# A change to a kernel

A Trainium2 kernel in raw Bass. Each change is traced through the code before it is run; then its result is given, and at the end why.

## The kernel

This version passes the check below. Parts that the changes do not touch are left out, as marked.

~~~python
from contextlib import ExitStack
import concourse.bass as bass
from concourse import mybir
ALU = mybir.AluOpType
ACT = mybir.ActivationFunctionType
F32 = mybir.dt.float32
F32R = mybir.dt.float32r
BF16 = mybir.dt.bfloat16
F16 = mybir.dt.float16
U8 = mybir.dt.uint8
I32 = mybir.dt.int32
AX_X = mybir.AxisListType.X
P = 128
N = 3125
E = 50000
H = 256
NT = -(-N // P)
NP = NT * P
LAST = N - (NT - 1) * P
BLK = 448
NB = -(-N // BLK)
LD = NB * BLK
JH = H // P
NG = 7
NCH = 392
GRP = NCH // NG
NE = -(-E // P)
ROWS_E = E // P
LAST_E = E - ROWS_E * P
NBAT = NCH // 8
KS = 416
NPASS = KS // 8
KQ = KS // 2
PAT = 17152
assert GRP * NG == NCH and NBAT * 8 == NCH and NPASS * 8 == KS and (NCH * P + NT * (P - 1)) // P <= KS
BN_EPS = 1e-5
SPARE = NP * LD
TINY = 1e-20
HEADS = 4
OC = H // HEADS
# ... lines 41 to 44 left out
RING = 6
# ... lines 46 to 53 left out
LG = 5
# ... lines 55 to 59 left out
FRONT_BANKS = (0, 4, 5, 6, 7)
SORT_G = EARLY + -(-NBAT // 3)
LEFT = (GRP - SORT_G) * NG
# ... lines 63 to 74 stand in the diff
assert MID_W == PAIR_0 * 2 * NG and GRP % 2 == 0
class Signal:
    def __init__(self, sem):
        self.sem, self.n, self.extra = sem, 0, 0
    def on(self, ins, by=1):
        ins.then_inc(self.sem, by)
        self.n += by
        return self.n + self.extra
def wait(eng, sem, value):
    if isinstance(value, int) and value <= 0:
        return
    eng.wait_ge(sem, value)
# ... lines 87 to 130 left out
def gnn_kernel(nc, x, src, dst, edge_weight, edge_rep, W1, g1, b1, W2a, g2a, b2a, W2b, g2b, b2b,
# ... lines 132 to 145 left out
    with ExitStack() as ctx:
        def sb(name, shape, dt=F32):
            return ctx.enter_context(nc.sbuf_tensor(name, shape, dt))
        def sem(name):
            return ctx.enter_context(nc.semaphore(name))
# ... lines 151 to 157 stand in the diff
        tab_x = nc.dram_tensor("tab_x", (NP, XE), F32).ap()
        tab_l = nc.dram_tensor("tab_l", (NP, HEADS), F32).ap()
        counts_rows = counts[0:SPARE].rearrange("(r c) o -> r (c o)", c=LD)
        weights_rows = weights[0:SPARE].rearrange("(r c) o -> r (c o)", c=LD)
        W_ = NT * H
        reg_at = -(-nc.sbuf_base // 32) * 32
        reg = sb("reg", [P, 6 * W_])
        def rounded(name, at, n):
            return nc.alloc_sbuf_tensor_at(name, [P, n], F32R, offset=reg_at + 4 * at)
        def typed(name, at, n, dt):
            return nc.alloc_sbuf_tensor_at(name, [P, n], dt, offset=at)
        def view(at, *dims):
            n = 1
            for d in dims:
                n *= d
            v = reg[:, at:at + n]
            if len(dims) == 1:
                return v
            if len(dims) == 2:
                return v.rearrange("p (a b) -> p a b", a=dims[0])
            return v.rearrange("p (a b c) -> p a b c", a=dims[0], b=dims[1])
        RA, RB, RC, RD, RE, RF = (k * W_ for k in range(6))
        x_nat = view(RA, NT, H)
        g_nat = view(RB, NT, H)
# ... lines 182 to 186 left out
        zeros = ring_t[:, 0:BLK]
# ... lines 188 to 209 left out
        en, en_odd = view(RD, NT, H), view(RB, NT, H)
        F0 = RE
        unit_at = F0
        unit_hot = [typed(f"unit_hot{k}", reg_at + 4 * unit_at + 2 * k * 8 * P, 8 * P, BF16) for k in range(2)]
        at = F0 + 8 * P
        hot_s = [typed(f"hot_s{k}", reg_at + 4 * at + 2 * k * BLK, KS, BF16) for k in range(8)]; at += 4 * BLK
        hot_l = [typed(f"hot_l{k}", reg_at + 4 * at + 4 * k * P, 2 * P, BF16) for k in range(8)]; at += 8 * P
        lane, slot = view(at, NCH), view(at + NCH, NCH); at += 2 * NCH
        int_a, int_b = view(at, NCH).bitcast(I32), view(at + NCH, NCH).bitcast(I32); at += 2 * NCH
        mean_row = view(at, H); at += H
# ... lines 220 to 243 stand in the diff
        rows_at = (tuple(RF + DR + k * UW for k in range(ROWS)),) * 4 + (
            (RF + LD, RF + LD + UW, RD + ROWS * UW, RD + (ROWS + 1) * UW),)
        assert DR + ROWS * UW <= W_ and LD + 2 * UW <= W_ and (ROWS + 2) * UW <= W_
        supT, x0T, dinv_row = view(RD, JH, NP), view(RE, JH, NP), view(RF, DR)
        gT2 = view(RF, JH, NP)
# ... lines 249 to 275 left out
        t_hi, t_nlo, t_w, t_cell, t_c, t_wc, vals_c, pay1 = [table(k) for k in range(8)]
        dist = [dist0, pay1[:, 0:P]]
        cw4 = typed("cw4", wts_at + 4 * 8 * NCH, 4 * NCH, BF16)[:, :].rearrange("p (c f) -> p c f", f=4)
        assert 10 * NCH <= CONV
        ix_w = wts[:, CONV:CONV + NCH].bitcast(I32)
        vals_w = wts[:, CONV + NCH:CONV + 2 * NCH]
        ix_c = wts[:, CONV + 2 * NCH:CONV + 3 * NCH].bitcast(I32)
# ... lines 283 to 288 stand in the diff
        after_p = sb("after_p", [P, P])
        steps = sb("steps", [P, KS], F16)
        absg, nb_row = sb("absg", [P, H]), sb("nb_row", [P, H])
        tile_ix = sb("tile_ix", [P, KS], I32)
        consts = sb("consts", [P, 16])
        my_row, spare, k_col, t_col, neg_a = (
            consts[:, 0:1], consts[:, 1:1 + NG], consts[:, 8:12], consts[:, 12:16], sb("neg_a", [P, JH]))
# ... lines 296 to 304 left out
        sc = sb("sc", [P, 4, NT])
        dinv = sb("dinv", [P, NT])
# ... lines 307 to 309 left out
        el = sb("el", [P, NT, HEADS])
        al = sb("al", [P, NT, HEADS])
        am = sb("am", [P, 2, NT])
        cnt = am[:, 1, :]
# ... lines 314 to 322 stand in the diff
        memset_done, consts_ready, raw_ready, x_loaded, er_loaded, w_loaded, w1_loaded = names(
            "memset_done", "consts_ready", "raw_ready", "x_loaded", "er_loaded", "w_loaded", "w1_loaded")
        g_loaded, w1_signed, zeroed_c, zeroed_w, conv_loaded = names(
            "g_loaded", "w1_signed", "zeroed_c", "zeroed_w", "conv_loaded")
# ... lines 327 to 329 left out
        centred, tables_stored, cells_ready_cp, cells_stored, raw_cvt = names(
            "centred", "tables_stored", "cells_ready_cp", "cells_stored", "raw_cvt")
        totals_ready, scanned, tables_ready = names("totals_ready", "scanned", "tables_ready")
        hot_ready, sorted_n, low_ready, dist_ready, hw_ready, deg_done = names(
# ... lines 334 to 336 left out
        pair_loaded = [sem(f"pair_loaded{k}") for k in range(2)]
        pair_tested, pair_tot, pair_ready = names("pair_tested", "pair_tot", "pair_ready")
        r_loaded = [sem(f"r_loaded{k}") for k in range(2)]
        count_added, weight_added, pool_go = names("count_added", "weight_added", "pool_go")
        tile_col, tile_row, tile_ready = names("tile_col", "tile_row", "tile_ready")
        s_low_ready, s_ix_ready, low_T, low_copied, low_stored = names(
# ... lines 343 to 352 stand in the diff
        ring_used, att_sig, att_mul = sem("ring_used"), sem("att_sig"), sem("att_mul")
        rows_high, rows_low = sem("rows_high"), sem("rows_low")
        lhs_in, lhs_high, lhs_low = sem("lhs_in"), sem("lhs_high"), sem("lhs_low")
        bnn_var, bnn_std, bnn_scale, bnn_relu = sem("bnn_var"), sem("bnn_std"), sem("bnn_scale"), sem("bnn_relu")
        sup_tail = sem("sup_tail")
        gat_w_ready, xt_stored, gi_ready, gat_loaded, l_stored, x_plus = names(
            "gat_w_ready", "xt_stored", "gi_ready", "gat_loaded", "l_stored", "x_plus")
        edge_l = [sem(f"edge_l{s}") for s in range(NSPLIT)]
        edge_x = [sem(f"edge_x{s}") for s in range(NSPLIT)]
        gi_cleared = sem("gi_cleared")
        exp_in, exp_out = sem("exp_in"), sem("exp_out")
        late_rows, xi_ready, xj_ready, out_t, stored = names("late_rows", "xi_ready", "xj_ready", "out_t", "stored")
        tail0, x_added = sem("tail0"), sem("x_added")
        def nat(d, rows=NP):
            return d[0:(NT - 1) * P].rearrange("(t p) c -> p t c", p=P)
# ... lines 368 to 373 left out
        def bcast(v, n):
            return v.unsqueeze(2).to_broadcast([v.shape[0], v.shape[1], n])
        def empty_bank(eng, g, also=()):
            eng.wait_ge(filled, g + 1)
# ... lines 378 to 383 stand in the diff
        def unit(q):
            return q // PU, q % PU // GU, q % GU // 2, q % 2
# ... lines 386 to 395 left out
        def lhs_split(pi, part):
            return lhs_r[lhs_at[pi][part]][:, :].rearrange("p (t c) -> p t c", c=H)
# ... lines 398 to 403 left out
        def high_rows(q):
# ... lines 405 to 415 left out
            else:
                nc.scalar.activation(high, ring[q % RING][:, 0:w], ACT.Identity,
                                     scale=dinv[:, t:t + 1]).then_inc(rows_high, 1)
        def low_rows(q):
            pi, _, t, _ = unit(q)
            w = unit_width(q)
            rows, high, low = ring[q % RING][:, 0:w], rows_split(pi, q)[:, 0:w].bitcast(F32), low_part(q)[:, 0:w]
# ... lines 423 to 426 left out
            else:
                nc.vector.scalar_tensor_tensor(low, rows, dinv[:, t:t + 1], high, ALU.mult,
                                               ALU.subtract).then_inc(rows_low, 1)
# ... lines 430 to 438 left out
        def _(sp):
            sp.wait_ge(memset_done, 1)
            full = 3 * P * P
            for raw, dram in ((raw_dst, dst), (raw_src, src), (raw_w, edge_weight)):
                sp.dma_start(raw[:, 0:3, :], dram[0:full].rearrange("(b p e) -> p b e", p=P, e=P)).then_inc(raw_ready, 16)
                sp.dma_start(raw[0:ROWS_E - 3 * P, 3, :], dram[full:ROWS_E * P].rearrange("(p e) -> p e", e=P)).then_inc(raw_ready, 16)
# ... lines 445 to 455 stand in the diff
                    sp.dma_start(rows[t * P:(t + 1) * P].rearrange("r (a b) -> r a b", a=NB), wide).then_inc(zeroed, 16)
                sp.dma_start(flat[SPARE:SPARE + n * P].rearrange("(a p) o -> p (a o)", p=P), zeros[:, 0:n]).then_inc(zeroed, 16)
            sp.wait_ge(low_copied, 1)
            sp.dma_start(low_rows_d[0:3 * P].rearrange("(b p) e -> p b e", p=P),
                         low_sb[:, 0:3 * P].rearrange("p (b e) -> p b e", e=P)).then_inc(low_stored, 16)
            sp.dma_start(low_rows_d[3 * P:KS], low_sb[4 * P - KS:P, 3 * P:4 * P]).then_inc(low_stored, 16)
            sp.wait_ge(low_stored, 32)
            def load_cells(g):
                sp.wait_ge(same_ready, cells_free(g))
                k, _ = cells_slot(g)
                sp.dma_start(cells_b[k], cells[g * NG:(g + 1) * NG].rearrange("a e -> (a e)").unsqueeze(0).to_broadcast([P, NG * P])).then_inc(r_loaded[k], 16)
            def load_low(i):
                if i >= 2:
                    sp.wait_ge(oT_ready, i - 1)
                sp.dma_start(dr[i % 2][:, :], low_rows_d[8 * i:8 * i + 8].rearrange("a e -> (a e)").unsqueeze(0).to_broadcast([P, 8 * P])).then_inc(dr_loaded[i % 2], 16)
            def store_z(s):
# ... lines 472 to 478 stand in the diff
                if i + 2 < NPASS:
                    load_low(i + 2)
                store_z(2 * i)
                store_z(2 * i + 1)
                for q in range(4 * i, 4 * i + 4):
                    if TESTED.get(q, GRP) + 2 < GRP:
# ... lines 485 to 491 stand in the diff
                sp.dma_start(cells_b[i % 2], cells[g * NG:(g + 1) * NG].rearrange("a e -> (a e)").unsqueeze(0).to_broadcast([P, NG * P])).then_inc(pair_loaded[i % 2], 16)
            sp.wait_ge(same_ready, NG * GRP)
# ... lines 494 to 501 stand in the diff
            def load_unit(q):
                pi, gi, t, h = unit(q)
# ... lines 504 to 509 left out
            def stream(pi):
                if pi == 1:
                    sp.wait_ge(weight_added, 16 * NE)
# ... lines 513 to 560 left out
        def _(pool):
# ... lines 562 to 575 left out
            def add_count(k):
                if k % NG == 0:
                    pool.wait_ge(cells_ready, k // NG + 1)
                    wait(pool, count_added, 16 * k)
# ... lines 580 to 582 left out
            def add_weight(k):
                if k < MID_W and k % NG == 0:
                    pool.wait_ge(cells_ready, k // NG + 1)
                    wait(pool, weight_added, 16 * k)
# ... lines 587 to 590 left out
                    pool.sem_inc(pool_go, 1)
                pool.indirect_dma_start(weights, bass.IndirectOffsetOnAxis(ap=ix_w[:, k:k + 1], axis=0),
# ... lines 593 to 599 stand in the diff
            done_c = done_w = 0
            def add_counts(n):
                nonlocal done_c
                for k in range(done_c, min(NE, done_c + n)):
                    add_count(k)
                done_c = min(NE, done_c + n)
            def add_weights(n):
# ... lines 607 to 609 left out
                done_w = min(NE, done_w + n)
            pool.wait_ge(zeroed_c, 16 * (NT + 1))
            add_counts(W_FROM)
            pool.wait_ge(zeroed_w, 16 * (NT + 1))
            while done_c < C_FIRST:
# ... lines 615 to 626 stand in the diff
                add_counts(NG)
                add_weights(W_MID[k % len(W_MID)])
            assert done_w == MID_W
            add_weights(NE)
            pool.memset(i_src[:, :], N).then_inc(gi_cleared, 1)
            pool.memset(i_dst[:, :], N).then_inc(gi_cleared, 1)
            pool.wait_ge(gi_cleared, 2)
            full = (NT - 1) * P
            for ix, dram in ((i_src, src), (i_dst, dst)):
                pool.dma_start(ix[:, 0:NT - 1], dram[0:full].rearrange("(t p) -> p t", p=P)).then_inc(gi_ready, 16)
                pool.dma_start(ix[0:LAST, NT - 1:NT], dram[full:N].unsqueeze(1)).then_inc(gi_ready, 16)
            pool.wait_ge(gi_ready, 64)
            pool.wait_ge(l_stored, 16)
            for s in range(NSPLIT):
                for t in range(s * LG, (s + 1) * LG):
                    pool.indirect_dma_start(el[:, t, :], None, tab_l,
                                            bass.IndirectOffsetOnAxis(ap=i_src[:, t:t + 1], axis=0)).then_inc(edge_l[s], 16)
# ... lines 644 to 651 left out
        def _(act):
# ... lines 653 to 655 left out
            def layernorm(k, before=lambda q: None, stage=None, dest=None):
                def apply(q):
                    act.wait_ge(ln_scale, k * (NT // LG) + q + 1)
                    for t in range(q * LG, (q + 1) * LG):
                        act.activation(g_nat[:, t, :], x_nat[:, t, :], ACT.Relu, bias=sc[:, 3, t:t + 1],
                                       scale=sc[:, 2, t:t + 1]).then_inc(ln_out, 1)
# ... lines 662 to 707 left out
            def load_cells(g):
                wait(act, same_ready, cells_free(g))
                k, _ = cells_slot(g)
                act.dma_start(cells_b[k], cells[g * NG:(g + 1) * NG].rearrange("a e -> (a e)").unsqueeze(0).to_broadcast([P, NG * P])).then_inc(r_loaded[k], 16)
# ... lines 712 to 722 left out
            load_cells(2)
            copy_pairs("P", g_nat)
# ... lines 725 to 733 stand in the diff
                for c in range(8 * i, 8 * i + 8):
                    wait(act, sorted_n, c - 7)
                    h, u = hot_l[c % 8], unit_hot[i % 2][:, c % 8 * P:(c % 8 + 1) * P]
                    act.activation(h[:, 0:P], u, ACT.Copy, scale=pay1[:, c:c + 1])
                    act.activation(h[:, P:2 * P], u, ACT.Copy, scale=pay2[:, c:c + 1]).then_inc(lanes_ready, 1)
                if i % 3 == 0:
# ... lines 740 to 759 stand in the diff
            def high_lhs(pi, s, dest, got):
                act.wait_ge(lhs_in, lhs_step(pi, s))
                act.activation(dest, got, ACT.Copy).then_inc(lhs_high, 1)
            def high_step(pi, s):
                ts = slice(s * LG, (s + 1) * LG)
                got = en if pi == 0 else view(lhs_at[pi][1], NT, H)
# ... lines 766 to 773 left out
            for stage, dest, nj in (("h2", h2T, 2 * JH), ("h3", h3T, JH)):
                if stage == "h3":
                    act.wait_ge(filled, number["h2", (2 * JH - 1, NB - 1)] + 1)
                for j in range(nj):
# ... lines 778 to 784 left out
                    for b in range(NB):
                        act.activation(dest[:, j, b * BLK:(b + 1) * BLK], dest[:, j, b * BLK:(b + 1) * BLK], ACT.Relu,
                                       bias=sc[:, 3, j:j + 1], scale=sc[:, 2, j:j + 1]).then_inc(bnn_relu, 1)
# ... lines 788 to 791 left out
            for j in range(JH):
                for b in range(NB):
                    bank = empty_bank(act, number["x0", (j, b)])
                    emptied(act.activation(x0T[:, j, b * BLK:(b + 1) * BLK], bank[:, 0:BLK], ACT.Relu,
                                           bias=vec[:, V0["lin0_b"] + j:V0["lin0_b"] + j + 1]))
# ... lines 797 to 815 left out
            for j in range(JH):
                for b in range(NB):
                    bank = empty_bank(act, number["xi", (j, b)])
                    emptied(act.activation(xiT[:, j, b * BLK:(b + 1) * BLK], bank[:, 0:BLK], ACT.Identity,
                                           bias=vec[:, V0["ab1"] + j:V0["ab1"] + j + 1]))
            for b in range(NB):
                bank = empty_bank(act, number["a1", (b,)])
                emptied(act.activation(a1row[:, b * BLK:(b + 1) * BLK], bank[:, 0:BLK], ACT.Identity,
                                       bias=epsc[:, 1:2]))
# ... lines 825 to 841 left out
        def _(pe):
# ... lines 843 to 987 left out
            for b, o in enumerate((0, P, 2 * P, KS - P)):
                m = pe.transpose(ps[6][:, b * P:(b + 1) * P], s_low[:, o:o + P], ident[:, :])
            m.then_inc(low_T, 1)
            pe.wait_ge(tile_ready, 1)
            pe.wait_ge(low_copied, 1)
# ... lines 993 to 998 stand in the diff
                    pe.wait_ge(z_ready, q - 1)
                if q % 4 == 0:
# ... lines 1001 to 1010 stand in the diff
                pe.wait_ge(low_ready, c + 1)
                pe.matmul(deg_bank[:, 0:2 * NT], low[c % 4], hw[c // 8 % 2][:, c % 8, :], start=(c == 0), stop=(c == NCH - 1),
                          skip_group_check=True).then_inc(deg_done, 1)
# ... lines 1014 to 1037 stand in the diff
                for q in range(4 * i, 4 * i + 4):
                    wait(pe, en_added, 2 * (q - 3))
                    for k in (2 * q, 2 * q + 1):
# ... lines 1041 to 1046 stand in the diff
                for y in range(NG):
                    for k in range(NG):
                        o = (k * NG + y) * P
                        m = pe.matmul(pair_bank_w[i % 2][:, 4 * y:4 * y + 4], cross[i % 2][:, o:o + P],
                                      cw4[:, (2 * (PAIR_0 + i) + 1) * NG + k, :], start=(k == 0), stop=(k == NG - 1),
                                      skip_group_check=True)
# ... lines 1053 to 1102 left out
        def _(v):
            step = Signal(ctx.enter_context(nc.semaphore("dve_step")))
            loop_signals = [step]
            def do(ins):
                v.wait_ge(step.sem, step.on(ins))
# ... lines 1108 to 1141 left out
            def max_zero(t):
                return v.tensor_scalar(t, t, 0.0, None, ALU.max)
# ... lines 1144 to 1193 left out
            def group_cells(g):
                v.wait_ge(same_tot, g + 1)
                gs = slice(g * NG, (g + 1) * NG)
                got = tot_bank[:, 0:4 * NG].rearrange("p (k f) -> p k f", f=4)
# ... lines 1198 to 1208 left out
            for t in range(NT):
                wait(v, totals_ready, t - 1)
                v.tensor_scalar(masks[:, t % 2 * NCH:(t % 2 + 1) * NCH], t_hi, float(t), None, ALU.is_equal, ALU.add,
                                accum_out=tot[:, t:t + 1]).then_inc(totals_ready, 1)
            do(v.tensor_copy(cols_ps, cols[:, :]))
# ... lines 1214 to 1220 stand in the diff
            do(v.tensor_scalar(sign, sign, 2.0, -1.0, ALU.mult, ALU.add))
            do(v.tensor_tensor(absg[:, :], absg[:, :], sign, ALU.mult))
            v.wait_ge(w1_loaded, 16)
            v.tensor_tensor(w1[:, :, :], w1[:, :, :], sign.unsqueeze(1).to_broadcast([P, 2 * JH, H]), ALU.mult).then_inc(w1_signed, 1)
# ... lines 1225 to 1245 left out
            for t in range(NT):
# ... lines 1247 to 1251 left out
                last = v.copy_predicated(pos, mask_t, scan[t % 2])
# ... lines 1253 to 1261 left out
            def centre(k, nat_t):
                bank = empty_bank(v, number["mean", (k,)])
                v.tensor_scalar(mean_row, bank[:, 0:H], 1.0 / N, None, ALU.mult).then_inc(drained_v, 1)
                after(number["mean", (k,)])
                v.tensor_tensor(nat_t, nat_t, mean_row.unsqueeze(1).to_broadcast([P, NT, H]), ALU.subtract).then_inc(centred, 1)
                v.wait_ge(centred, k + 1)
            def one_hots(i):
                wait(v, lanes_ready, 8 * (i - 1))
                v.tensor_tensor(unit_hot[i % 2][:, :].rearrange("p (k e) -> p k e", k=8), cols_ps.unsqueeze(1).to_broadcast([P, 8, P]),
                                bcast(lane[:, 8 * i:8 * i + 8], P), ALU.is_equal).then_inc(unit_ready, 1)
                for c in range(8 * i, 8 * i + 8):
                    wait(v, sorted_n, c - 7)
# ... lines 1274 to 1279 stand in the diff
                wait(v, deg_done, 8 * (i - 1))
                cs, h = slice(8 * i, 8 * i + 8), hw[i % 2]
                do(v.tensor_tensor(h[:, :, NT:2 * NT], cols_ps[:, 0:NT].unsqueeze(1).to_broadcast([P, 8, NT]), bcast(t_hi[:, cs], NT),
                                   ALU.is_equal))
                v.tensor_tensor(h[:, :, 0:NT], h[:, :, NT:2 * NT], bcast(t_w[:, cs], NT), ALU.mult).then_inc(hw_ready, 1)
            for i in range(NBAT):
# ... lines 1286 to 1288 left out
                if i == 33:
                    v.wait_ge(q_high_ready, 1)
                    v.tensor_tensor(q_low[:, :], q_nat.rearrange("p t c -> p (t c)"), lhs_r[RB][:, :].bitcast(F32), ALU.subtract).then_inc(q_ready, 1)
# ... lines 1292 to 1297 left out
            v.wait_ge(sorted_n, NCH)
# ... lines 1299 to 1303 left out
            v.tensor_scalar(s_low, sort_bank[1][:, 0:KS], -1.0, None, ALU.add).then_inc(s_low_ready, 1)
            v.wait_ge(tile_row, 1)
            v.tensor_copy(tile_ix[0:1, :], ps[7][0:1, 0:KS]).then_inc(tile_ready, 1)
            v.wait_ge(low_T, 1)
            v.tensor_copy(low_sb[:, :], ps[6][:, :]).then_inc(low_copied, 1)
            v.wait_ge(zeroed_c, 16 * (NT + 1))
            v.wait_ge(zeroed_w, 16 * (NT + 1))
            def destination_T(i):
# ... lines 1312 to 1382 stand in the diff
                                ALU.is_equal).then_inc(hotd_ready, 1)
            def messages(i):
                v.wait_ge(z_loaded[i % 3], 16 * (i // 3 + 1))
# ... lines 1386 to 1396 stand in the diff
                    v.wait_ge(m_sum, q + 1)
                    wait(v, en_added, k - 1)
                    at_t = (en, en_odd)[k % 2][:, bass.ds(tiles[k % 8], 1), :]
# ... lines 1400 to 1405 stand in the diff
                for k in range(NG):
                    c = (2 * (PAIR_0 + i) + 1) * NG + k
# ... lines 1408 to 1410 left out
            def pair_cells(i):
# ... lines 1412 to 1414 left out
                got = pair_bank_w[i % 2][:, 0:4 * NG].rearrange("p (k f) -> p k f", f=4)
# ... lines 1416 to 1439 left out
            def edge_new(s):
                for t in range(s * LG, (s + 1) * LG):
                    last = v.scalar_tensor_tensor(en[:, t, :], nb_row[:, :], cnt[:, t:t + 1], en[:, t, :], ALU.mult, ALU.subtract)
# ... lines 1443 to 1464 left out
            for r, (stage, src_T, nj, gam, bet) in enumerate((("h2", h2T, 2 * JH, "g2a", "b2a"), ("h3", h3T, JH, "g2b", "b2b"))):
                for j in range(nj):
                    for b in range(NB):
                        v.wait_ge(drained_a, nth[number[stage, (j, b)]])
                        last = v.bn_stats(stats[:, j * NB + b, :], src_T[:, j, b * BLK:min(N, (b + 1) * BLK)])
# ... lines 1470 to 1637 left out
~~~

## The check

Each version is built for the chip and then run in the instruction-level simulator with its race detector on. The run must end, and the outputs must be finite and agree with the reference within bounds. A version can fail by a data race, a semaphore race, a deadlock, NaN or inf, wrong values, a read of memory that it has not written, or a refusal by the build. The simulator fills memory that was never written with NaN and refuses most reads of bytes that still belong to an earlier tile.

## Change 1, to the kernel above

~~~diff
--- before.py
+++ after.py
@@ -63,12 +63,14 @@
 TESTS = [range(q * LEFT // KQ, (q + 1) * LEFT // KQ) for q in range(KQ)]
 TESTED = {q: SORT_G + n // NG for q in range(KQ) for n in TESTS[q] if n % NG == NG - 1}
 assert len(TESTED) == GRP - SORT_G
-ZS, SQ = 8, 4
+ZS = 8
+ZW = 2 * H + 8
+P_PART = 7
 C_FIRST = 112
-C_PER = 1
-W_FROM, W_PER, W_MID = 42, 7, (7, 7, 4, 3, 7)
+C_EVERY = 8
+W_FROM, W_PER, W_MID = 42, 7, (4,) * 15 + (3,)
 FIRST_W = -(-max(0, C_FIRST - W_FROM) // NG) * W_PER
-LEFT_C = -(-(NE - -(-(C_FIRST + KS // 4 * C_PER) // NG) * NG) // NG)
+LEFT_C = -(-(NE - -(-(C_FIRST + KS // C_EVERY) // NG) * NG) // NG)
 MID_W = -(-FIRST_W // NG) * NG + sum(W_MID[k % len(W_MID)] for k in range(LEFT_C))
 PAIR_0 = -(-MID_W // (2 * NG))
 PAIRS = GRP // 2 - PAIR_0
@@ -151,7 +153,7 @@
         ctx.enter_context(nc.allow_non_contiguous_dma(reason="channel vectors onto partitions"))
         counts = nc.dram_tensor("counts", (SPARE + NG * P, 1), F32).ap()
         weights = nc.dram_tensor("weights", (SPARE + 2 * NG * P, 1), F32).ap()
-        tab_p = nc.dram_tensor("tab_p", (NP, H), F32).ap()
+        tab_p = nc.dram_tensor("tab_p", (NP, 2 * H), F32).ap()
         zbuf = nc.dram_tensor("zbuf", (P, KS, H), F32).ap()
         cells = nc.dram_tensor("cells", (NCH, P), F32).ap()
         low_rows_d = nc.dram_tensor("low_rows_d", (KS, P), BF16).ap()
@@ -220,24 +222,31 @@
         assert at <= F0 + W_
         tmp_s = [view(at + k * KS, KS) for k in range(2)]; at += 2 * KS
         low_sb = typed("low_sb", reg_at + 4 * at, 4 * P, BF16); at += 2 * P
-        assert at <= F0 + 11264
-        gp = view(F0, 8, H)
-        Z_AT = F0 + 8 * H
-        zz = [view(Z_AT + k * 2 * H, 2 * H) for k in range(ZS)]
-        zsq = [view(Z_AT + (ZS + k) * 2 * H, 2 * H) for k in range(SQ)]
-        assert (ZS + SQ) * 2 * H <= 24 * H
-        def z_both(q):
-            return view(Z_AT + q % ZS * 2 * H, 2, (ZS + q % SQ - q % ZS) * 2 * H)[:, :, 0:2 * H]
-        zsum = view(F0, 4 * H)
-        dr = [typed(f"dr{k}", reg_at + 4 * (F0 + 32 * H) + 2 * k * 8 * P, 8 * P, BF16) for k in range(2)]
-        oT = [rounded(f"oT{k}", F0 + 36 * H + k * 8 * P, 8 * P) for k in range(2)]
+        low_sb_end = at
+        at = F0 + 28 * H
+        p_high = [view(at + k * P_PART * H, P_PART, H) for k in range(2)]
+        p_high_r = [rounded(f"p_high_r{k}", at + k * P_PART * H, P_PART * H) for k in range(2)]
+        assert low_sb_end <= at and at + 2 * P_PART * H <= 6 * W_ - NG * P
+        gp = view(F0, 8, 2 * H)
+        gp_r = rounded("gp_r", F0, 8 * 2 * H)
+        Z_AT = F0 + 16 * H
+        zz = [view(Z_AT + k * ZW, ZW) for k in range(ZS)]
+        def z_rows(q):
+            return view(Z_AT + q % ZS * ZW + 2, 2, H + 2)[:, :, 0:H]
+        at = Z_AT + ZS * ZW
+        dr = [typed(f"dr{k}", reg_at + 4 * at + 2 * k * 8 * P, 8 * P, BF16) for k in range(2)]
+        at += 8 * P
+        oT = [rounded(f"oT{k}", at + k * 8 * P, 8 * P) for k in range(2)]
+        at += 2 * 8 * P
+        ident_r = rounded("ident_r", at, P)
+        assert at + P <= 6 * W_ - NG * P and at >= F0 + 28 * H + 2 * P_PART * H
         at = F0 + 44 * H
         low = [view(at + k * P, P) for k in range(4)]
         dist0 = view(at + 4 * P, P)
         assert at + 5 * P <= 6 * W_ - NG * P
         zin = [view(F0 + 8 * H + k * 8 * H, 8, H) for k in range(3)]
         hot_d = [view(F0 + k * 8 * P, 8, P) for k in range(2)]
-        var_t, mean_t = view(F0, H), view(F0 + H, H)
+        diag_t = view(F0, JH, P)
         uT, h2T, h3T = view(RD, JH, NP), view(RE, 2 * JH, NP), view(RD, JH, NP)
         lhs_at = ((RB, RE), (RB, RC), (RB, RC), (RB, RC), (RB, RE))
         DR = (NB - 1) * BLK
@@ -283,6 +292,8 @@
         s_ix = w1_flat[:, 0:KS].bitcast(I32)
         s_low = w1_flat[:, KS:2 * KS]
         ident = sb("ident", [P, P])
+        bn_c = sb("bn_c", [P, 8, JH])
+        g_col, b_col = sb("g_col", [P, JH]), sb("b_col", [P, JH])
         ones = sb("ones", [P, P])
         cols = sb("cols", [P, P])
         prior = sb("prior", [P, P])
@@ -314,9 +325,9 @@
         banks = ctx.enter_context(nc.psum_tensor("banks", [P, 8 * 512], F32))
         ps = [banks[:, k * 512:(k + 1) * 512] for k in range(8)]
         pair_bank_w = (ps[1], ps[6])
-        deg_bank, tot_bank, stat_bank, sort_bank = ps[0], ps[1], ps[4], (ps[4], ps[5])
+        deg_bank, tot_bank, stat_bank, sort_bank = ps[0], ps[1], (ps[6], ps[7]), (ps[4], ps[5])
         mask, cols_ps = banks[:, 2 * 512:2 * 512 + NG * P], banks[:, 2 * 512 + NG * P:4 * 512]
-        nb_ps, zacc = ps[2][:, 0:H], banks[:, 6 * 512:8 * 512]
+        nb_ps = ps[2][:, 0:H]
         assert NG * P + P == 2 * 512
         def names(*given):
             return [sem(n) for n in given]
@@ -343,10 +354,11 @@
             "s_low_ready", "s_ix_ready", "low_T", "low_copied", "low_stored")
         gathered = [sem(f"gathered{k}") for k in range(8)]
         dr_loaded = [sem(f"dr_loaded{k}") for k in range(2)]
-        oT_ready, zq_done, z_ready, sq_ready, z_acc = names("oT_ready", "zq_done", "z_ready", "sq_ready", "z_acc")
+        oT_ready, zq_done, z_ready, z_acc, pads_ready = names("oT_ready", "zq_done", "z_ready", "z_acc", "pads_ready")
+        p_high_ready, p_low_ready, p_stored = names("p_high_ready", "p_low_ready", "p_stored")
         z_stored = [sem(f"z_stored{k}") for k in range(ZS // 2)]
-        stat_done, bn_var, bn_std, edge_bn, deg_var, deg_std, abs_a, a_cols, gT_scaled = names(
-            "stat_done", "bn_var", "bn_std", "edge_bn", "deg_var", "deg_std", "abs_a", "a_cols", "gT_scaled")
+        bn_var, bn_std, deg_var, deg_std, nb_ready, nb_rows, gT_scaled = names(
+            "bn_var", "bn_std", "deg_var", "deg_std", "nb_ready", "nb_rows", "gT_scaled")
         z_loaded = [sem(f"z_loaded{k}") for k in range(3)]
         hotd_ready, msg_ready, m_sum, en_added = names("hotd_ready", "msg_ready", "m_sum", "en_added")
         ring_full = [sem(f"ring_full{k}") for k in range(RING)]
@@ -378,6 +390,8 @@
             return ps[bank_of[g]]
         def tiles_of(key, per):
             return range(key[-1] * per, min(NT, key[-1] * per + per))
+        p_parts = [range(a, min(NT, a + P_PART)) for a in range(0, NT, P_PART)]
+        TABLE_STORES = 1 + len(p_parts) + 2 + 3
         passes = ["agg0", "agg10", "agg11", "agg12", "agg3"]
         GU = 2 * NT
         PU = len(GROUPS) * GU
@@ -445,11 +459,13 @@
                 sp.dma_start(raw[ROWS_E - 3 * P:ROWS_E - 3 * P + 1, 3, 0:LAST_E],
                              dram[ROWS_E * P:E].unsqueeze(0)).then_inc(raw_ready, 16)
             sp.dma_start(absg[:, :], g1.unsqueeze(0).to_broadcast([P, H])).then_inc(g_loaded, 16)
-            sp.dma_start(nb_row[:, :], b1.unsqueeze(0).to_broadcast([P, H])).then_inc(g_loaded, 16)
+            sp.dma_start(g_col[:, :], g1.rearrange("(j p) -> p j", p=P)).then_inc(g_loaded, 16)
+            sp.dma_start(b_col[:, :], b1.rearrange("(j p) -> p j", p=P)).then_inc(g_loaded, 16)
             sp.dma_start(epsc[:, 0:1], epsilon.unsqueeze(0).to_broadcast([P, 1])).then_inc(g_loaded, 16)
             sp.dma_start(w1[:, :, :], W1.rearrange("(j p) n -> p j n", p=P)).then_inc(w1_loaded, 16)
             sp.wait_ge(memset_done, 2)
-            sp.dma_start(tab_p[N:NP], zeros[0:NP - N, 0:H]).then_inc(tables_stored, 16)
+            sp.dma_start(tab_p[N:NP].rearrange("r (a b) -> r a b", a=2),
+                         zeros[0:NP - N, 0:H].unsqueeze(1).to_broadcast([NP - N, 2, H])).then_inc(tables_stored, 16)
             wide = zeros.unsqueeze(1).to_broadcast([P, NB, BLK])
             for rows, flat, zeroed, n in ((counts_rows, counts, zeroed_c, NG), (weights_rows, weights, zeroed_w, 2 * NG)):
                 for t in range(NT):
@@ -472,7 +488,7 @@
                 sp.wait_ge(z_ready, 2 * s + 2)
                 for q in (2 * s, 2 * s + 1):
                     sp.dma_start(zbuf[:, 2 * q:2 * q + 2, :],
-                                 zz[q % ZS].rearrange("p (a c) -> p a c", c=H)).then_inc(z_stored[s % (ZS // 2)], 16)
+                                 z_rows(q)).then_inc(z_stored[s % (ZS // 2)], 16)
             load_low(0)
             load_low(1)
             for i in range(NPASS):
@@ -485,7 +501,6 @@
                         load_cells(TESTED[q] + 2)
             for s in range(ZS // 2):
                 sp.wait_ge(z_stored[s], 32 * len(range(s, KQ // 2, ZS // 2)))
-            sp.wait_ge(z_acc, KQ)
             def load_pair(i):
                 wait(sp, pair_tested, NG * (i - 1))
                 g = 2 * (PAIR_0 + i)
@@ -494,8 +509,8 @@
             load_pair(0)
             load_pair(1)
             for i in range(NPASS):
-                if i == 2:
-                    sp.wait_ge(stat_done, 1)
+                if i == 0:
+                    sp.wait_ge(z_acc, KQ)
                 if i >= 3:
                     sp.wait_ge(m_sum, 4 * (i - 2))
                 sp.dma_start(zin[i % 3], zbuf[:, 8 * i:8 * i + 8, :]).then_inc(z_loaded[i % 3], 16)
@@ -593,7 +608,7 @@
                                         vals_w[:, k:k + 1], None, compute_op=ALU.add).then_inc(weight_added, 16)
             def gather(k):
                 if k >= 8 and k % 2 == 0:
-                    pool.wait_ge(z_ready, (k - 8) // 2 + 1)
+                    pool.wait_ge(zq_done, (k - 8) // 2 + 1)
                     pool.sem_inc(pool_go, 1)
                 pool.indirect_dma_start(gp[:, k % 8, :], None, tab_p,
                                         bass.IndirectOffsetOnAxis(ap=s_ix[:, k:k + 1], axis=0)).then_inc(gathered[k % 8], 16)
@@ -615,12 +630,12 @@
                 add_counts(NG)
                 add_weights(W_PER)
             pool.wait_ge(s_ix_ready, 1)
-            pool.wait_ge(tables_stored, 16 * 4)
+            pool.wait_ge(tables_stored, 16 * TABLE_STORES)
             pool.sem_inc(pool_go, 1)
             for k in range(KS):
                 gather(k)
-                if k % 4 == 3:
-                    add_counts(C_PER)
+                if k % C_EVERY == C_EVERY - 1:
+                    add_counts(1)
             add_counts(-done_c % NG)
             add_weights(-done_w % NG)
             for k in range(-(-(NE - done_c) // NG)):
@@ -725,9 +740,27 @@
             load_cells(3)
             load_cells(5)
             act.wait_ge(centred, 1)
-            act.dma_start(nat(tab_p), g_nat[:, 0:NT - 1, :]).then_inc(tables_stored, 16)
-            act.dma_start(tab_p[(NT - 1) * P:(NT - 1) * P + 48], g_nat[0:48, NT - 1, :]).then_inc(tables_stored, 16)
-            act.dma_start(tab_p[(NT - 1) * P + 48:N], g_nat[48:LAST, NT - 1, :]).then_inc(tables_stored, 16)
+            def store_rows(got, t0, part):
+                cs = slice(part * H, (part + 1) * H)
+                end = t0 + got.shape[1]
+                full = min(end, NT - 1)
+                act.dma_start(tab_p[t0 * P:full * P, cs].rearrange("(t p) c -> p t c", p=P),
+                              got[:, 0:full - t0, :]).then_inc(tables_stored, 16)
+                if end == NT:
+                    o, k = full * P, full - t0
+                    act.dma_start(tab_p[o:o + 48, cs], got[0:48, k, :]).then_inc(tables_stored, 16)
+                    act.dma_start(tab_p[o + 48:N, cs], got[48:LAST, k, :]).then_inc(tables_stored, 16)
+            for k, ts in enumerate(p_parts):
+                n = len(ts)
+                if k >= 2:
+                    act.wait_ge(tables_stored, 16 * k)
+                act.activation(p_high_r[k % 2][:, 0:n * H].rearrange("p (t c) -> p t c", c=H),
+                               g_nat[:, ts[0]:ts[-1] + 1, :], ACT.Copy).then_inc(p_high_ready, 1)
+                act.wait_ge(p_high_ready, k + 1)
+                wait(act, p_low_ready, k - 1)
+                store_rows(p_high[k % 2][:, 0:n, :], ts[0], 0)
+            act.wait_ge(p_low_ready, len(p_parts))
+            store_rows(g_nat, 0, 1)
             load_cells(4)
             for i in range(NBAT):
                 act.wait_ge(unit_ready, i + 1)
@@ -740,20 +773,27 @@
                     load_cells(EARLY + i // 3 + 2)
                 if i == 30:
                     act.wait_ge(centred, 2)
-                    act.wait_ge(tables_stored, 16 * 4)
+                    act.wait_ge(tables_stored, 16 * TABLE_STORES)
                     act.activation(lhs_r[RB][:, :], q_nat, ACT.Copy).then_inc(q_high_ready, 1)
             for i in range(NPASS):
                 for q in range(4 * i, 4 * i + 4):
-                    act.wait_ge(z_ready, q + 1)
-                    act.activation(zsq[q % SQ], zz[q % ZS], ACT.Square).then_inc(sq_ready, 1)
-                    for c in (2 * q, 2 * q + 1) if i < NBAT else ():
-                        act.activation(dist[c % 2], cols[:, :], ACT.Abs, bias=t_nlo[:, c:c + 1]).then_inc(dist_ready, 1)
-                        act.wait_ge(dist_ready, c + 1)
-                        wait(act, deg_done, c - 3)
-                        act.activation(low[c % 4], dist[c % 2], ACT.Relu, bias=1.0, scale=-1.0).then_inc(low_ready, 1)
-            act.wait_ge(g_loaded, 48)
+                    act.wait_ge(zq_done, q + 1)
+                    if q == 0:
+                        act.wait_ge(pads_ready, 1)
+                    if q >= ZS:
+                        act.wait_ge(z_stored[q // 2 % (ZS // 2)], 32 * (q // ZS))
+                        act.wait_ge(z_acc, q - ZS + 1)
+                    act.activation(z_rows(q), ps[4 + q % 2].rearrange("p (a c) -> p a c", c=H), ACT.Copy).then_inc(z_ready, 1)
+            act.wait_ge(g_loaded, 64)
             act.wait_ge(bn_var, 1)
-            act.activation(var_t, var_t, ACT.Sqrt).then_inc(bn_std, 1)
+            act.activation(bn_c[:, 3, :], bn_c[:, 2, :], ACT.Sqrt).then_inc(bn_std, 1)
+            for c in range(NCH):
+                if c % 8 == 0:
+                    wait(act, m_sum, 4 * (c // 8 - 1))
+                act.activation(dist[c % 2], cols[:, :], ACT.Abs, bias=t_nlo[:, c:c + 1]).then_inc(dist_ready, 1)
+                act.wait_ge(dist_ready, c + 1)
+                wait(act, deg_done, c - 3)
+                act.activation(low[c % 4], dist[c % 2], ACT.Relu, bias=1.0, scale=-1.0).then_inc(low_ready, 1)
             act.wait_ge(deg_var, 1)
             act.activation(sc[:, 1, :], sc[:, 0, :], ACT.Sqrt).then_inc(deg_std, 1)
             act.activation(gT[:, :, :], gT[:, :, :], ACT.Identity, scale=epsc[:, 3:4]).then_inc(gT_scaled, 1)
@@ -993,6 +1033,7 @@
             pe.wait_ge(q_ready, 1)
             q_high = lhs_r[RB][:, :].rearrange("p (t c) -> p t c", c=H)
             q_lo = q_low[:, :].rearrange("p (t c) -> p t c", c=H)
+            gp_rows = gp_r[:, :].rearrange("p (k c) -> p k c", c=2 * H)
             tiles = [None] * KS
             def add_q(q):
                 if q >= 2:
@@ -1001,10 +1042,25 @@
                     pe.wait_ge(oT_ready, q // 4 + 1)
                     tiles[2 * q:2 * q + 8] = [pe.value_load(tile_ix[0:1, k:k + 1], min_val=0, max_val=NT - 1) for k in range(2 * q, 2 * q + 8)]
                 for k in (2 * q, 2 * q + 1):
+                    pe.wait_ge(gathered[k % 8], 16 * (k // 8 + 1))
+                bank, s = ps[4 + q % 2], 2 * q % 8
+                for part in range(2):
+                    pe.matmul(bank[:, 0:2 * H], ident_r[:, :], gp_rows[:, s:s + 2, part * H:(part + 1) * H],
+                              start=part == 0, stop=False, skip_group_check=True)
+                for k in (2 * q, 2 * q + 1):
                     for part in (q_high, q_lo):
-                        m = pe.matmul(ps[4 + q % 2][:, k % 2 * H:(k % 2 + 1) * H], oT[q // 4 % 2][:, k % 8 * P:(k % 8 + 1) * P],
-                                      part[:, bass.ds(tiles[k], 1), :], start=part is q_high, stop=part is q_lo)
+                        m = pe.matmul(bank[:, k % 2 * H:(k % 2 + 1) * H], oT[q // 4 % 2][:, k % 8 * P:(k % 8 + 1) * P],
+                                      part[:, bass.ds(tiles[k], 1), :], start=False, stop=part is q_lo, skip_group_check=True)
                 m.then_inc(zq_done, 1)
+            def square_sums(q):
+                pe.wait_ge(z_ready, q + 1)
+                for k in range(2):
+                    for j in range(JH):
+                        o = 2 + k * (H + 2) + j * P
+                        a = o - 2 if j == 0 else o
+                        m = pe.matmul(stat_bank[j][:, 0:P + 2], zz[q % ZS][:, o:o + P], zz[q % ZS][:, a:a + P + 2],
+                                      start=(q == 0 and k == 0), stop=(q == KQ - 1 and k == 1))
+                m.then_inc(z_acc, 1)
             def degrees(c):
                 if c % 8 == 0:
                     pe.wait_ge(hw_ready, c // 8 + 1)
@@ -1014,24 +1070,19 @@
             for i in range(NPASS):
                 for q in range(4 * i, 4 * i + 4):
                     add_q(q)
-                    if i and i <= NBAT:
-                        degrees(2 * q - 8)
-                        degrees(2 * q - 7)
+                    if q >= 2:
+                        square_sums(q - 2)
                     if q - 2 in TESTED:
                         group_totals(TESTED[q - 2])
+            square_sums(KQ - 2)
+            square_sums(KQ - 1)
             for q in (KQ - 2, KQ - 1):
                 if q in TESTED:
                     group_totals(TESTED[q])
-            pe.wait_ge(z_acc, KQ + 1)
-            for part in range(2):
-                for k in range(2):
-                    o = (2 * part + k) * H
-                    m = pe.matmul(stat_bank[:, part * H:(part + 1) * H], ones[:, :], zsum[:, o:o + H], start=(k == 0), stop=(k == 1))
-            m.then_inc(stat_done, 1)
-            pe.wait_ge(abs_a, 1)
+            pe.wait_ge(nb_ready, 1)
             for j in range(JH):
-                m = pe.transpose(ps[5][:, j * P:(j + 1) * P], absg[:, j * P:(j + 1) * P], ident[:, :])
-            m.then_inc(a_cols, 1)
+                m = pe.matmul(nb_ps[:, j * P:(j + 1) * P], bn_c[:, 7, j:j + 1].to_broadcast([P, P]), ident[:, :], start=True, stop=True)
+            m.then_inc(nb_rows, 1)
             for i in range(NPASS):
                 pe.wait_ge(hotd_ready, i + 1)
                 pe.wait_ge(msg_ready, i + 1)
@@ -1041,6 +1092,9 @@
                         m = pe.matmul(ps[4 + q % 4][:, k % 2 * H:(k % 2 + 1) * H], hot_d[i % 2][:, k % 8, :], zin[i % 3][:, k % 8, :],
                                       start=True, stop=True)
                     m.then_inc(m_sum, 1)
+                    if i < NBAT:
+                        degrees(2 * q)
+                        degrees(2 * q + 1)
             def pair_totals(i):
                 pe.wait_ge(pair_tested, NG * (i + 1))
                 wait(pe, pair_ready, i - 1)
@@ -1214,7 +1268,7 @@
             do(v.memset(mask[:, 0:(NG - 1) * P], 1.0))
             do(v.tensor_copy(mask[:, (NG - 1) * P:NG * P], prior[:, :]))
             equal_group(0)
-            v.wait_ge(g_loaded, 48)
+            v.wait_ge(g_loaded, 64)
             sign = scan[0][:, 0:H]
             v.tensor_scalar(epsc[:, 3:4], epsc[:, 0:1], 1.0, None, ALU.add)
             do(v.tensor_scalar(sign, absg[:, :], 0.0, None, ALU.is_ge))
@@ -1274,6 +1328,12 @@
                     v.tensor_scalar(hot_s[c % 8][:, :], steps[:, :], slot[:, c:c + 1], None, ALU.is_equal).then_inc(hot_ready, 1)
             for k, nat_t in enumerate((g_nat, q_nat)):
                 centre(k, nat_t)
+            do(v.tensor_copy(ident_r[:, :], ident[:, :]))
+            for k, ts in enumerate(p_parts):
+                tiles_k = slice(ts[0], ts[-1] + 1)
+                v.wait_ge(p_high_ready, k + 1)
+                v.tensor_tensor(lhs_split(0, 0)[:, tiles_k, :], g_nat[:, tiles_k, :], p_high[k % 2][:, 0:len(ts), :],
+                                ALU.subtract).then_inc(p_low_ready, 1)
             group_cells(2)
             equal_group(3)
             def degree_rows(i):
@@ -1312,71 +1372,47 @@
                 v.wait_ge(dr_loaded[i % 2], 16 * (i // 2 + 1))
                 wait(v, zq_done, 4 * (i - 1))
                 v.tensor_scalar(oT[i % 2][:, :], dr[i % 2][:, :], my_row, None, ALU.is_equal).then_inc(oT_ready, 1)
-            def add_z(q):
-                for k in (2 * q, 2 * q + 1):
-                    v.wait_ge(gathered[k % 8], 16 * (k // 8 + 1))
-                v.wait_ge(zq_done, q + 1)
-                wait(v, z_stored[q // 2 % (ZS // 2)], 32 * (q // ZS))
-                k = 2 * q % 8
-                v.tensor_tensor(zz[q % ZS], ps[4 + q % 2],
-                                gp[:, k:k + 2, :].rearrange("p a c -> p (a c)"), ALU.add).then_inc(z_ready, 1)
-            zacc2 = zacc.rearrange("p (a b) -> p a b", a=2)
-            def sum_z(q):
-                v.wait_ge(sq_ready, q + 1)
-                if q == 0:
-                    v.tensor_copy(zacc2, z_both(0)).then_inc(z_acc, 1)
-                    return
-                v.wait_ge(z_acc, q)
-                v.tensor_tensor(zacc2, zacc2, z_both(q), ALU.add).then_inc(z_acc, 1)
+            z_ring = view(Z_AT, ZS, ZW)
+            v.memset(z_ring[:, :, 0:2], 1.0)
+            v.memset(z_ring[:, :, H + 2:H + 4], 1.0)
+            v.memset(z_ring[:, :, 2 * H + 4:2 * H + 6], 1.0).then_inc(pads_ready, 1)
             destination_T(0)
             for i in range(NPASS):
                 if i + 1 < NPASS:
                     destination_T(i + 1)
-                if i < NBAT:
-                    degree_rows(i)
                 for q in range(4 * i, 4 * i + 4):
-                    add_z(q)
-                    if q >= 2:
-                        sum_z(q - 2)
                     if q - 4 in TESTED:
                         group_cells(TESTED[q - 4])
                     for n in TESTS[q]:
                         equal_cells(SORT_G + n // NG, n % NG)
-            sum_z(KQ - 2)
-            sum_z(KQ - 1)
-            v.wait_ge(z_acc, KQ)
-            v.tensor_copy(zsum, zacc).then_inc(z_acc, 1)
             v.memset(en, 0.0)
             v.memset(en_odd, 0.0)
             for q in range(KQ - 4, KQ):
                 if q in TESTED:
                     group_cells(TESTED[q])
-            v.wait_ge(stat_done, 1)
-            do(v.tensor_scalar(mean_t, stat_bank[:, 0:H], 1.0 / E, None, ALU.mult))
-            do(v.tensor_tensor(var_t, mean_t, mean_t, ALU.mult))
-            do(v.scalar_tensor_tensor(var_t, stat_bank[:, H:2 * H], 1.0 / E, var_t, ALU.mult, ALU.subtract))
-            do(max_zero(var_t))
-            v.tensor_scalar(var_t, var_t, BN_EPS, None, ALU.add).then_inc(bn_var, 1)
-            v.wait_ge(deg_done, NCH)
-            do(v.tensor_copy(cnt, deg_bank[:, NT:2 * NT]))
-            do(v.tensor_scalar(dinv[:, :], deg_bank[:, 0:NT], 0.0, None, ALU.is_gt))
-            do(v.tensor_tensor(sc[:, 2, :], deg_bank[:, 0:NT], dinv[:, :], ALU.mult))
-            do(v.tensor_tensor(sc[:, 2, :], sc[:, 2, :], dinv[:, :], ALU.subtract))
-            v.tensor_scalar(sc[:, 0, :], sc[:, 2, :], 1.0, None, ALU.add).then_inc(deg_var, 1)
+            v.wait_ge(z_acc, KQ)
+            mean_c, sq_c, var_c, std_c, a_c, ra_c, bt_c, nb_c = (bn_c[:, k, :] for k in range(8))
+            for j in range(JH):
+                o = 2 if j == 0 else 0
+                v.tensor_tensor(diag_t[:, j, :], stat_bank[j][:, o:o + P], ident[:, :], ALU.mult)
+                last = v.tensor_scalar(mean_c[:, j:j + 1], stat_bank[j][:, 0:1] if j == 0 else stat_bank[j][:, P:P + 1], 1.0 / E, None, ALU.mult)
+            do(last)
+            do(v.tensor_reduce(sq_c, diag_t, AX_X, ALU.add))
+            do(v.tensor_tensor(var_c, mean_c, mean_c, ALU.mult))
+            do(v.scalar_tensor_tensor(var_c, sq_c, 1.0 / E, var_c, ALU.mult, ALU.subtract))
+            do(max_zero(var_c))
+            v.tensor_scalar(var_c, var_c, BN_EPS, None, ALU.add).then_inc(bn_var, 1)
+            do(v.tensor_scalar(bt_c, g_col[:, :], 0.0, None, ALU.is_ge))
+            do(v.tensor_scalar(bt_c, bt_c, 2.0, -1.0, ALU.mult, ALU.add))
+            do(v.tensor_tensor(bt_c, g_col[:, :], bt_c, ALU.mult))
             v.wait_ge(bn_std, 1)
-            do(v.reciprocal(var_t, var_t))
-            do(v.tensor_tensor(absg[:, :], absg[:, :], var_t, ALU.mult))
-            v.tensor_scalar(absg[:, :], absg[:, :], TINY, None, ALU.max).then_inc(abs_a, 1)
-            v.wait_ge(abs_a, 1)
-            do(v.reciprocal(var_t, absg[:, :]))
-            do(v.tensor_tensor(nb_row[:, :], nb_row[:, :], var_t, ALU.mult))
-            do(v.tensor_tensor(nb_row[:, :], mean_t, nb_row[:, :], ALU.subtract))
-            do(v.tensor_copy(nb_ps, nb_row[:, :]))
-            v.wait_ge(deg_std, 1)
-            do(v.reciprocal(sc[:, 2, :], sc[:, 1, :]))
-            do(v.tensor_tensor(dinv[:, :], dinv[:, :], sc[:, 2, :], ALU.mult))
-            v.wait_ge(a_cols, 1)
-            do(v.tensor_scalar(neg_a[:, :], ps[5][:, 0:H].rearrange("p (j c) -> p j c", j=JH)[:, :, 0], -1.0, None, ALU.mult))
+            do(v.reciprocal(a_c, std_c))
+            do(v.tensor_tensor(a_c, bt_c, a_c, ALU.mult))
+            do(v.tensor_scalar(a_c, a_c, TINY, None, ALU.max))
+            do(v.reciprocal(ra_c, a_c))
+            do(v.tensor_tensor(nb_c, b_col[:, :], ra_c, ALU.mult))
+            v.tensor_tensor(nb_c, mean_c, nb_c, ALU.subtract).then_inc(nb_ready, 1)
+            do(v.tensor_scalar(neg_a[:, :], a_c, -1.0, None, ALU.mult))
             def destinations(i):
                 wait(v, m_sum, 4 * (i - 1))
                 v.tensor_tensor(hot_d[i % 2], cols_ps.unsqueeze(1).to_broadcast([P, 8, P]), bcast(s_low[:, 8 * i:8 * i + 8], P),
@@ -1386,11 +1422,16 @@
                 v.tensor_tensor(zin[i % 3], zin[i % 3], nb_ps.unsqueeze(1).to_broadcast([P, 8, H]),
                                 ALU.max).then_inc(msg_ready, 1)
             destinations(0)
+            degree_rows(0)
+            v.wait_ge(nb_rows, 1)
+            do(v.tensor_copy(nb_row[:, :], nb_ps))
             messages(0)
             for i in range(NPASS):
                 if i + 1 < NPASS:
                     destinations(i + 1)
                     messages(i + 1)
+                if i + 1 < NBAT:
+                    degree_rows(i + 1)
                 tiles = [v.value_load(tile_ix[0:1, k:k + 1], min_val=0, max_val=NT - 1) for k in range(8 * i, 8 * i + 8)]
                 for k in range(8 * i, 8 * i + 8):
                     q = k // 2
@@ -1400,6 +1441,15 @@
                     v.tensor_tensor(at_t, at_t, ps[4 + q % 4][:, k % 2 * H:(k % 2 + 1) * H].unsqueeze(1), ALU.add).then_inc(en_added, 1)
             v.wait_ge(en_added, KS)
             do(v.tensor_tensor(en, en, en_odd, ALU.add))
+            v.wait_ge(deg_done, NCH)
+            do(v.tensor_copy(cnt, deg_bank[:, NT:2 * NT]))
+            do(v.tensor_scalar(dinv[:, :], deg_bank[:, 0:NT], 0.0, None, ALU.is_gt))
+            do(v.tensor_tensor(sc[:, 2, :], deg_bank[:, 0:NT], dinv[:, :], ALU.mult))
+            do(v.tensor_tensor(sc[:, 2, :], sc[:, 2, :], dinv[:, :], ALU.subtract))
+            v.tensor_scalar(sc[:, 0, :], sc[:, 2, :], 1.0, None, ALU.add).then_inc(deg_var, 1)
+            v.wait_ge(deg_std, 1)
+            do(v.reciprocal(sc[:, 2, :], sc[:, 1, :]))
+            do(v.tensor_tensor(dinv[:, :], dinv[:, :], sc[:, 2, :], ALU.mult))
             def pair_tests(i):
                 v.wait_ge(pair_loaded[i % 2], 16 * (i // 2 + 1))
                 wait(v, pair_tot, i - 1)
~~~

### Trace

1. Hunks in order.
- Constants: `ZW` = 520, `P_PART` = 7, count/weight schedule.
- `tab_p` becomes 512 columns wide (high, low).
- Layout from F0: `p_high`, wide `gp`, padded `zz`, `dr`, `oT`, `ident_r`, `diag_t`.
- `bn_c`, `g_col`, `b_col`; `stat_bank` moves to banks 6 and 7; `zacc` goes.
- Semaphores `pads_ready`, `p_high_ready`, `p_low_ready`, `nb_ready`, `nb_rows`.
- SP: column loads, double zero row, `z_rows` stores, `z_acc` wait.
- Pool: `gather` waits `zq_done`; `TABLE_STORES`.
- ACT: split table stores, evacuation into `z_rows`, degree work moved later.
- PE: `ident_r` adds gathered rows, `square_sums`, `nb_ps` matmul, degrees moved.
- DVE: `ident_r`, low parts, pad memsets, column statistics, degree work moved.

2. Layout, in floats from F0 (W_ = 6400, limit 12800 - 896 = 11904). Printed lines give: `unit_hot` to 1024, `hot_s` to 2816, `hot_l` to 3840, lanes and ints to 5408, `mean_row` to 5664, `tmp_s` to 6496, `low_sb` 6496..6752. `p_high` is 7168..10752. `gp` is 0..4096, `zz` 4096..8256, `dr` to 9280, `oT` to 11328, `ident_r` to 11456. The asserts hold: 6752 <= 7168, 10752 <= 11904, 11328 >= 10752. `ident_r` is written before the sort loop and touches none of the printed sort buffers.

3. Does `low` (11264..11776) damage `oT` and `ident_r`? ACT writes `low` only after `act.wait_ge(bn_var, 1)`. DVE raises that after `v.wait_ge(z_acc, KQ)`, and the last `square_sums` follows every `add_q`. Closed.

4. Count of table stores. 25 tiles in parts of 7, 7, 7, 4 give 4 + 2 high stores, 3 low stores and 1 zero store: 10, equal to `1 + len(p_parts) + 2 + 3`. Gather and `q_high` wait for all 160. DVE overwrites `g_nat` with the low part only after `p_high_ready` k+1, so ACT has read it. The low store waits for all four parts. These close.

5. Reuse of `p_high[0]` at k = 2. `act.wait_ge(tables_stored, 16 * k)` asks for 32. Three stores may be in flight on that semaphore: SP's zero store, part 0 and part 1, 48 in all. Can 32 arrive without part 0? The Trainium skill's DMA page says completion is not FIFO per issuing engine and that DMAs in flight sharing one semaphore can fill each other's count. The zero store plus some increments of part 0 and some of part 1 can make 32, so ACT may overwrite `p_high[0]` while part 0's DMA still reads it. k = 3 has the same shape with 48 of 64.

6. Padded rows. `z_rows` covers 2..258 and 260..516; pads are 0:2, 258:260, 516:518. In `square_sums`, j = 0 reads from o - 2, so column 0 is the ones column and the diagonal starts at 2. j = 1 reads 130 columns from o, so column 128 is a pad. For k = 1, o = 260 and a = 258. The reader uses exactly these columns. Values close.

7. Who held the pad addresses before? The memsets are:
`v.memset(z_ring[:, :, 0:2], 1.0)`, then H+2, then 2H+4.
Slot 4 starts at 4096 + 4*520 = 6176, and its pads are 6176, 6434 and 6692..6694. Slot 5 starts at 6696, with pad 6696..6698. `low_sb` is 6496..6752, so 6692..6694 and 6696..6698 lie inside it.
`low_sb` is read by SP: `sp.wait_ge(low_copied, 1)`, then two DMAs with `then_inc(low_stored, 16)`. Both read all 128 partitions or the tail of `low_sb`. Float 6692 is offset 196, or bf16 element 392, inside the `3 * P:4 * P` block of the second DMA, whose source is partitions `4 * P - KS:P`, i.e. 96..127. The memset spans all partitions, so bytes really overlap.

8. Is DVE ordered behind those DMAs? Its lines are `v.tensor_copy(low_sb[:, :], ps[6][:, :]).then_inc(low_copied, 1)`, then waits on `zeroed_c` and `zeroed_w`, then the definition of `destination_T`, then the memsets. The two waits concern the DRAM zero fill issued by SP before the `low_sb` store. `low_stored` is awaited by SP alone. The first DVE wait that implies it is `dr_loaded` inside `destination_T(0)`, called after the memsets. Line numbering leaves no unseen line between the zero waits and the body of `destination_T`. In the old code the first write of `zz` came after `zq_done`, which came after `oT_ready`, `dr_loaded` and `low_stored`; the removed order has no replacement here. The memset starts shortly after the copy, while the store has about 2 us of fixed cost. This follows to a failure: an SBUF write unordered against a DMA read.

9. Remaining places. `gather` waits `zq_done`, and PE is the reader of `gp`. ACT's slot reuse waits both `z_stored` and `z_acc`. Bank reuse: `add_q`'s wait at q >= 2 is `z_ready` q - 1, which ACT raises after reading the bank. Banks 6 and 7 held `low_T` and the tile row; PE waits `tile_ready` and `low_copied`. `m_sum` writes bank 6 at q = 2 only after `hotd_ready` and `msg_ready`, behind DVE's statistics reads.

10. `nb_ps` in bank 2 overlays `mask`. PE writes it after `nb_ready`, after DVE's last `equal_cells` test; DVE meanwhile uses `cols_ps`, in bank 3, and waits `nb_rows` before reading. The matmul gives sum over k of nb[k]*ident[k,n], the intended row. `sc`, `cnt` and `dinv` are computed after `deg_done` NCH, and ACT supplies all 392 columns, which PE takes in passes `i < NBAT`. `degree_rows(i)` needs `deg_done` 8(i-1), PE's pass i-2, which is already fed. No cycle shows.

11. Weighing: the pad memset against the `low_sb` store is unordered on every schedule. The `p_high` reuse comes earlier in the run; it is likewise an ACT write against a DMA read, or a count that different stores can meet. The forecast is a data race, with the `z_ring` memset over `low_sb` as the certain one.

Verdict before the run: it fails with a data race (chance of passing: 6 in 100).

### Result

The version read memory that it had not written, or went out of bounds.

~~~text
RuntimeError: Attempt to read data for sbuf tensor reg (id: 6) accessed memory that's potentially conflicting with
  - p_high_r0_75 (line 168, 
~~~

## Trying a fix

The message says that a read through tensor `reg` met bytes held by `p_high_r0_75`; it is cut after "(line 168, ". `p_high[0]` is a `view` of `reg`, while ACT writes those bytes through `p_high_r[0]`. The new store and DVE's subtraction then read `p_high`. Older lines instead read a rounded tensor with its own `.bitcast(F32)`. The `p_high = [view(...)]` line sets it off. A repair must read through the tensor that wrote. The same slip stands twice more: `lhs_split(0, 0)` writes the low part and `store_rows(g_nat, 0, 1)` reads `reg`; `gather` writes `gp` and PE reads `gp_r`. Steps 5 and 8 name two further gaps, mended here: a count of 48 at k = 2, and a DVE wait on `low_stored`.

~~~diff
--- before.py
+++ after.py
@@ -225,8 +225,7 @@
         low_sb_end = at
         at = F0 + 28 * H
-        p_high = [view(at + k * P_PART * H, P_PART, H) for k in range(2)]
         p_high_r = [rounded(f"p_high_r{k}", at + k * P_PART * H, P_PART * H) for k in range(2)]
+        p_high = [r[:, :].bitcast(F32).rearrange("p (t c) -> p t c", c=H) for r in p_high_r]
         assert low_sb_end <= at and at + 2 * P_PART * H <= 6 * W_ - NG * P
-        gp = view(F0, 8, 2 * H)
         gp_r = rounded("gp_r", F0, 8 * 2 * H)
         Z_AT = F0 + 16 * H
@@ -611,5 +610,5 @@
                     pool.wait_ge(zq_done, (k - 8) // 2 + 1)
                     pool.sem_inc(pool_go, 1)
-                pool.indirect_dma_start(gp[:, k % 8, :], None, tab_p,
+                pool.indirect_dma_start(gp_r[:, k % 8 * 2 * H:(k % 8 + 1) * 2 * H], None, tab_p,
                                         bass.IndirectOffsetOnAxis(ap=s_ix[:, k:k + 1], axis=0)).then_inc(gathered[k % 8], 16)
             done_c = done_w = 0
@@ -754,5 +753,5 @@
                 n = len(ts)
                 if k >= 2:
-                    act.wait_ge(tables_stored, 16 * k)
+                    act.wait_ge(tables_stored, 16 * (k + 1))
                 act.activation(p_high_r[k % 2][:, 0:n * H].rearrange("p (t c) -> p t c", c=H),
                                g_nat[:, ts[0]:ts[-1] + 1, :], ACT.Copy).then_inc(p_high_ready, 1)
@@ -761,5 +760,5 @@
                 store_rows(p_high[k % 2][:, 0:n, :], ts[0], 0)
             act.wait_ge(p_low_ready, len(p_parts))
-            store_rows(g_nat, 0, 1)
+            store_rows(lhs_r[RB][:, :].bitcast(F32).rearrange("p (t c) -> p t c", c=H), 0, 1)
             load_cells(4)
             for i in range(NBAT):
@@ -1373,4 +1372,5 @@
                 wait(v, zq_done, 4 * (i - 1))
                 v.tensor_scalar(oT[i % 2][:, :], dr[i % 2][:, :], my_row, None, ALU.is_equal).then_inc(oT_ready, 1)
+            v.wait_ge(low_stored, 32)
             z_ring = view(Z_AT, ZS, ZW)
             v.memset(z_ring[:, :, 0:2], 1.0)
~~~

Every printed read of the rounded bytes now goes through the tensor that wrote them, and the two waits count every store issued so far: 48 and 64 on `tables_stored`, 32 on `low_stored`. Neither wait closes a cycle, and no space changes. The main new risk is the gather, whose F32 source now meets an F32R destination; the Pool queue may cast, but the build could refuse it for an indirect DMA. Left-out readers of these bytes are a smaller risk. Chance of passing: 56 in 100.

The patched version failed with a data race.

~~~text
RaceCondition: Single-core race (core 0)
WRITE(p_high_r0_75) without proper synchronization with prior op READ(p_high_r0_75) which is DVE instruction #260, but this WRITE is only synchronized with DVE instructions through #256.
Prior Instruction I-36013 : DVE TensorTensor wait:S[p_high_ready]>=1 out=[dt.float32r@lhs_r1_84_set:[[6400, 128], [1, 1792]]] in=[dt.float32@reg_set+6400:[[38400, 128], [1, 1792]], dt.float32@p_high_r0_75_set:[[1792, 128], [1, 1792]]] op=AluOpType.subtract  update:S[p_low_ready]++1
Current Instruction I-6481 : ACT Activation wait:S[tables_stored]>=48 out=[dt.float32r@p_high_r0_75_set:[[1792, 128], [1, 1792]]] in=[dt.float32@reg_set+9984:[[38400, 128], [1, 1792]], 0, 1, 0] func=ActivationFunctionType.Copy  update:S[p_high_ready]++1
~~~

### A second try, on top of the first

The first fault is gone: the run passes the refused read of `p_high`, and another fault that it hid shows. ACT's third high copy rewrites `p_high_r0_75` after 48 on `tables_stored`, but DVE #260, the subtraction that reads it and raises `p_low_ready`, is unordered; ACT has DVE only through #256. `wait(act, p_low_ready, k - 1)` stands after the copy it should guard. The repair puts it before: at k = 2 it asks for 1, the reader of part 0. The same slip, a wait behind its write, stands at `v.memset(en_odd, 0.0)`: `en_odd` is RB, where PE still reads `q_high` in the last `add_q` calls. DVE has awaited only `zq_done` 4 * (NPASS - 2) there, and `v.wait_ge(z_acc, KQ)` follows, so it moves above both memsets.

~~~diff
--- before.py
+++ after.py
@@ -754,8 +754,8 @@
                 if k >= 2:
                     act.wait_ge(tables_stored, 16 * (k + 1))
+                    act.wait_ge(p_low_ready, k - 1)
                 act.activation(p_high_r[k % 2][:, 0:n * H].rearrange("p (t c) -> p t c", c=H),
                                g_nat[:, ts[0]:ts[-1] + 1, :], ACT.Copy).then_inc(p_high_ready, 1)
                 act.wait_ge(p_high_ready, k + 1)
-                wait(act, p_low_ready, k - 1)
                 store_rows(p_high[k % 2][:, 0:n, :], ts[0], 0)
             act.wait_ge(p_low_ready, len(p_parts))
@@ -1386,4 +1386,5 @@
                     for n in TESTS[q]:
                         equal_cells(SORT_G + n // NG, n % NG)
+            v.wait_ge(z_acc, KQ)
             v.memset(en, 0.0)
             v.memset(en_odd, 0.0)
@@ -1391,5 +1392,4 @@
                 if q in TESTED:
                     group_cells(TESTED[q])
-            v.wait_ge(z_acc, KQ)
             mean_c, sq_c, var_c, std_c, a_c, ra_c, bt_c, nb_c = (bn_c[:, k, :] for k in range(8))
             for j in range(JH):
~~~

DVE's subtraction of part k - 2 needs nothing from ACT beyond `p_high_ready` k - 1, already raised, so the moved wait cannot deadlock. The `z_acc` wait needs PE, ACT, Pool and SP, and all tests that they need from DVE precede it; Pool's counts between gathers reach only early groups. The simulator has not yet reached the F32R gather, the sort or the moved degree work, whose `hw` buffers lie in left-out lines. A further fault there is the main risk. Chance of passing: 57 in 100.

The patched version passed the check.

The run confirms that the F32R gather builds and that the mended order satisfies the detector; the patched version was not run on a chip. The hunks that change a tensor's name change no address and mend only what the check refused; the moved `p_low_ready` wait adds an order that was missing. That the moved `z_acc` wait closes no cycle rests on `group_totals` and `cells_free`, whose lines are left out; only the passing run bears it out. The memset, `low_stored` and count hunks were not tested alone. Waiting for 16 * (k + 1) also holds each copy for part k - 1's store, more than slot reuse needs, and gives up that overlap; one semaphore per slot would keep it. "awaited only `zq_done`" is too strong: `group_cells` also waits on `same_tot`, though not for the last `add_q`.

## Why change 1 failed

The deciding rule, from the check's text and the message, is that bytes belong to the tensor that last wrote them, and most reads under another name are refused. In the printed lines before the change, `g_nat` was written and stored under `reg` alone. For this read a chip is likely unharmed: the addresses agree and both readers wait on `p_high_ready`.

The run of the first try showed a second fault, of order: a write that reuses a slot must be ordered after each reader of the slot's old bytes, and a wait that gives this order must stand before the write. A wait placed after the write holds only what follows.

On a chip. Only the checker objects to the refused read of `p_high`; by the code and the pages no harm to the result on a chip follows from that read (not run).

The trace in hindsight. Step 4 is where it went wrong: "These close" rested on counts and order alone. It never asked under which name `p_high` was written and read, nor noticed the low part written through `lhs_split` and stored through `g_nat`. Step 9 passed `gp` likewise.

Step 5 looked at the DMA reader of `p_high[0]` and missed the plainer hazard, DVE's read. The run of the first try reported it as a data race, so the forecast kind did occur, behind the refused read.

Step 9, headed as the remaining places, also left out `v.memset(en_odd, 0.0)`. The old code waited for `z_acc` before this memset, while the change put `v.wait_ge(z_acc, KQ)` after it. The patched version restores that order.

The pad race of steps 7 and 8 recounts correctly. Step 11 ranked it as the certain one although the table stores run earlier. No run reported it or the race of the `en_odd` memset, since both were mended before a run could reach them.

To carry over. When a change lays a rounded tensor over a view of `reg`, check for each read under which of the two names its bytes were last written; most reads under the other name are refused even where a semaphore orders them.
